# A change to a kernel

A Trainium2 kernel in raw Bass. Each change is traced through the code before it is run; then its result is given, and at the end why.

## The inputs

The reference program's inputs, by name, type and shape:

~~~text
x: float32 [16, 512, 128]
adj: float32 [512, 512]
L0_gnn_alpha_train: float32 [512]
L0_gnn_w: float32 [128, 128]
L0_gnn_d: float32 [128]
L0_gnn_fc_in_w: float32 [128, 128]
L0_gnn_fc_in_b: float32 [128]
L1_gnn_W1: float32 [128, 128]
L1_gnn_b1: float32 [128]
L1_gnn_W2: float32 [128, 128]
L1_gnn_b2: float32 [128]
~~~

## The kernel

This version passes the check below. Parts that the changes do not touch are left out, as marked.

~~~python
import math
import numpy as np
import concourse.bass as bass
from concourse import mybir
from contextlib import ExitStack
F32 = mybir.dt.float32
ALU = mybir.AluOpType
ACT = mybir.ActivationFunctionType
AX = mybir.AxisListType
P = 128
N = 512
T = N // P
D = 128
B = 16
C = B * D
STEPS = 8
BINOMIAL = [[math.comb(n, i) for i in range(STEPS + 1)] for n in range(STEPS + 1)]
DT = 1.0 / STEPS
LEAF = 16
LEVELS = [32, 64, 128, 256, 512]
EPS = 2.0 ** -24
LN_EPS = 1e-5
TINY = 1e-34
BIG = 1024.0
CHUNKS = 24
SWEEPS = 4
SMALLEST_SQUARE = 1e-36
STEEPEST = 1e18
CHAIN = 8
PANEL = 16
SPARK = 1e-16
STEP3 = 3
EULER_GROUPS = 127
EULER_UNITS = 551
STREAMS = {4: (2, 3, 5), 3: (2, 2, 4), 2: (0, 0, 1), 1: (0, 0, 0)}
BY_TENSOR = 5
NEWTON = 9
INV = 7
def shape_constants():
    p = np.arange(P)
    k = (np.arange(T)[None, :] * P + p[:, None])[:, :, None]
    c = np.arange(N)[None, None, :]
    q = np.arange(P)
    sib = np.zeros((P, INV, P))
    for s in range(INV):
        w = 1 << s
        sib[:, s] = (p[:, None] // (2 * w) == q[None] // (2 * w)) & (p[:, None] // w != q[None] // w)
    return {
        "c_ident": np.concatenate([np.eye(P), np.eye(P)[:, :1]], 1),
        "c_before": (c < k).reshape(P, T * N),
        "c_notafter": (BIG * (c <= k)).reshape(P, T * N),
        "c_iota": np.broadcast_to(np.arange(N)[None], (P, N)),
        "c_leaf": (c[:, 0] // LEAF == p[:, None]),
        "c_base": np.stack([(k[:, :, 0] // b) * b for b in LEVELS], 1).reshape(P, len(LEVELS) * T),
        "c_own": np.stack([(p[:, None] // b == q[None] // b) for b in LEVELS[:2]], 1).reshape(P, 2 * P),
        "c_sib": sib.reshape(P, INV * P),
        "c_upper": (q[None] > p[:, None]),
        "c_lower": (q[None] < p[:, None]),
        "c_eye": np.broadcast_to(np.stack([np.eye(LEAF), np.eye(LEAF)[::-1]]).reshape(1, 2 * LEAF * LEAF), (P, 2 * LEAF * LEAF)),
    }
class Chain:
    def __init__(self, eng, sem):
        self.eng, self.sem, self.n = eng, sem, 0
    def __call__(self, ins):
        self.post(ins)
        self.sync()
    def post(self, ins):
        ins.then_inc(self.sem, 1)
        self.n += 1
    def sync(self):
        self.eng.wait_ge(self.sem, self.n)
    def mark(self, ins):
        self.post(ins)
        return self.n
    def wait(self, number):
        self.eng.wait_ge(self.sem, number)
    def restart(self):
        self.sync()
        self.eng.sem_clear(self.sem)
        self.n = 0
def take(eng, sem):
    eng.wait_ge(sem, 1)
    eng.sem_clear(sem)
def wide(ap, n):
    return ap.unsqueeze(2).broadcast_to([ap.shape[0], ap.shape[1], n])
def eig_gnn(nc, x, adj, alpha, w, d, fcw, fcb, W1, b1, W2, b2, consts, out, stop=99):
    ctx = ExitStack()
    with ctx:
        def sb(name, shape):
            return ctx.enter_context(nc.sbuf_tensor(name, shape, F32))
        def sem(name):
            return ctx.enter_context(nc.semaphore(name))
        ps = [ctx.enter_context(nc.psum_tensor(f"ps{i}", [P, N], F32)) for i in range(8)]
        ident = sb("ident", [P, P + 1])
        iota = sb("iota", [P, N])
        G = sb("G", [P, STEPS, P])
# ... lines 97 to 102 left out
        before = sb("before", [P, T, N])
# ... lines 104 to 123 left out
        A = sb("A", [P, T, N])
        AsT = sb("AsT", [P, T, N])
        UR = sb("UR", [P, 2 * T * N])
        U = UR[:, 0:T * N].rearrange("p (t n) -> p t n", t=T)
# ... lines 128 to 130 left out
        m1 = sb("m1", [P, T, N])
# ... lines 132 to 137 left out
        NL = N // LEAF
# ... lines 139 to 145 left out
        roots = qspace[:, 512:512 + 9 * LEAF].rearrange("p (k a b) -> p k a b", k=3, a=3)
# ... lines 147 to 233 left out
        merge_chain = sem("merge_chain")
# ... lines 235 to 278 left out
        couplings_z_ready = sem("couplings_z_ready")
        z_rows_ready = sem("z_rows_ready")
        permutation_ready = sem("permutation_ready")
        sorted_rows_ready = sem("sorted_rows_ready")
        sorted_vectors_ready = sem("sorted_vectors_ready")
        z_squares_ready = sem("z_squares_ready")
        z_roots_ready = sem("z_roots_ready")
        basis_ready = sem("basis_ready")
        basis_transposed = sem("basis_transposed")
        basis_t_stored = sem("basis_t_stored")
        square_lengths_ready = sem("square_lengths_ready")
        lengths_ready = sem("lengths_ready")
        coefficients_ready = sem("coefficients_ready")
        coefficients_transposed = sem("coefficients_transposed")
        coefficients_t_stored = sem("coefficients_t_stored")
        new_vectors_ready = sem("new_vectors_ready")
        new_vectors_stored = sem("new_vectors_stored")
        BF16 = mybir.dt.bfloat16
        lanes = sb("lanes", [P, 42, T])
        split = ctx.enter_context(nc.sbuf_tensor("split", [P, 4, 2 * T], BF16))
        blocks = sb("blocks", [P, 6, N // LEVELS[0]])
        rows = [hT[:, i * 540:i * 540 + N + 2] for i in range(15)]
        perm16 = h[:, 1, 0:T * N // 2].bitcast(BF16).rearrange("p (t n) -> p t n", t=T)
        inv = h[:, 0, :].rearrange("p (t n) -> p t n", t=T)
        prod = h[:, 2, 0:N]
        m2w = h[:, 3, :].rearrange("p (t n) -> p t n", t=T)
        U_row = h[:, 2, N:2 * N]
        own_m = h[:, 2, 2 * N:2 * N + 3 * P].rearrange("p (a b) -> p a b", a=3)
        NPART = 3
        m1w = m1[:, :, :].rearrange("p t n -> p (t n)")
        lnv = sb("lnv", [P, 4, B])
# ... lines 310 to 315 left out
        def windows(b):
            wl = max(b, P)
            return [(w, wl, range(w // P, (w + wl) // P)) for w in range(0, N, wl)]
        def window(b, j):
            wl = max(b, P)
            w0 = j * P // wl * wl
            return slice(w0, w0 + wl)
        def while_leaves_left(eng, more, ready, sweep, after=None):
            left = eng.alloc_register("leaves_left")
            eng.wait_ge(ready, 1)
            eng.sem_clear(ready)
            with eng.Fori(0, CHUNKS):
                eng.reg_load(left, more[0:1, 0:1].bitcast(mybir.dt.int32))
                with eng.If_ne(left, 0):
                    with eng.Fori(0, SWEEPS):
                        sweep()
                    if after:
                        after()
                    take(eng, ready)
        NOTE = small[:, 23:24]
        S0, RN, Q, RQ, HK, RB, SG, GT, GZ, INVB, NINVB, U1, TMP, P0, BETAQ, RB0, HAL = (small[:, i:i + 1] for i in range(17))
        NA, CY = small[:, 44:49], small[:, 50:52]
        XN, N2, AL = (NA[:, i:i + 1] for i in (2, 3, 4))
        corr, y, z, ucN, tcol, y0, acorr, yq = (c4[:, i, :] for i in range(8))
        MB, SPART, MBS = small[:, 32:33], small[:, 33:34], small[:, 34:36]
# ... lines 341 to 343 left out
        def tiles_on(k):
            return slice((k + 1) // P, T)
        def window_of(k):
            tp = (k + 1) // P
            return tp, T - tp, (k + 1) % P
        def panels():
            for kb in range(PANEL, N - 1, PANEL):
                tp, n_on, pp = window_of(kb)
                if kb + 3 + n_on < N - 1:
                    yield kb, tp, n_on
# ... lines 354 to 358 left out
        def panel_stage(k):
            kb = k - k % PANEL
            if kb in panel_at and k - kb < 3 + panel_at[kb][2]:
                return (kb, k - kb) + panel_at[kb]
            return None
        def column_of(k, tiles, s):
            return pairs[:, tiles, k, s]
# ... lines 366 to 384 left out
        def euler_units(k):
            return units_of[k]
        def product_by_tensor(k):
            return window_of(k)[1] == 1 or BY_TENSOR <= window_of(k)[1]
# ... lines 389 to 401 left out
        def place_leaf(eng, b):
            p0 = (b % per) * LEAF
            eng.dma_start(Vt[p0:p0 + LEAF, b // per, b * LEAF:(b + 1) * LEAF], Zq[b:b + 1, :, :]).then_inc(leaves_placed, 16)
        @block.sync
        def _(sp):
            sp.dma_start(m1[:, :, :], adj.rearrange("(j p) n -> p j n", p=P)).then_inc(adj_loaded, 16)
            sp.dma_start(ident[:, :], consts["c_ident"]).then_inc(tables_loaded, 16)
            sp.dma_start(lower[:, :], consts["c_lower"]).then_inc(tables_loaded, 16)
# ... lines 410 to 450 left out
        def _(pe):
# ... lines 452 to 464 left out
            def spread(bank, column, t=0):
                for j in range(t, T):
                    last = nc.tensor.transpose(bank[:, j * P:(j + 1) * P], column[:, j:j + 1].broadcast_to([P, P]),
                                               ident[:, 0:P])
                return last
            pe.wait_ge(inverse_roots_ready, 1)
            spread(ps[0], c4[:, 10, :]).then_inc(inverse_roots_row_ready, 1)
            def euler():
# ... lines 473 to 493 left out
                nc.tensor.matmul(ps[6 + n % 2][:, tile(0)], wTd[:, :], wT[:, :], start=True, stop=False)
                nc.tensor.matmul(ps[6 + n % 2][:, tile(0)], ident[:, 0:P], cI[:, :], start=False, stop=True).then_inc(euler_ready, 1)
                n += 1
                yield
# ... lines 498 to 597 left out
            def reflected_product(k):
                tp, n_on, pp = window_of(k)
                if n_on >= 2:
                    pe.wait_ge(z_ready, k + 1)
                    nc.tensor.matmul(ps[4][:, 64:65], ones[:, :], SPART, start=True, stop=True).then_inc(s_ready, 1)
                else:
                    pe.wait_ge(zq_ready, k + 1)
                    nc.tensor.matmul(ps[4][:, 64:66], z[:, 0:1].broadcast_to([P, P]), flat[:, tp, 2 * k:2 * k + 4:3],
                                     start=True, stop=True).then_inc(s_ready, 1)
            def keep_clock(halves):
                for _ in range(halves):
                    nc.tensor.matmul(ps[1][:, 0:2 * P].rearrange("p (a d) -> p a d", a=2), ident[:, 0:P],
                                     ident[:, 0:P].unsqueeze(1).broadcast_to([P, 2, P]), start=True, stop=True)
# ... lines 611 to 620 left out
                def pivot_row():
                    if npend:
                        pe.wait_ge(r_ready, k)
                        nc.tensor.matmul(ps[4][:, 0:2 * npend], over(one), flat[:, tp, 2 * first:2 * k],
                                         start=True, stop=True).then_inc(pivot_row_ready, 1)
# ... lines 626 to 716 left out
            def count_left():
                take(pe, left_ready)
                nc.tensor.matmul(ps[0][0:1, 0:1], qs[:, 8:9], ones[0:NL, 0:1], start=True, stop=True).then_inc(left_summed, 1)
# ... lines 720 to 863 left out
        def _(pool):
# ... lines 865 to 881 left out
            def preparations():
                pool.wait_ge(weights_loaded, 16 * 8)
                ts(dcol[:, :], dcol[:, :], 0.0, 1.0, ALU.max, ALU.min).then_inc(constants_ready, 1)
                pool.wait_ge(gate_ready, 1)
                yield
# ... lines 887 to 934 left out
            def products():
                z.post(tt(zcos[:, :, :], Zr[:, :, :], over_rows(cos_r), ALU.mult))
                z(nc.gpsimd.tensor_copy(znsin[:, :, :], over_rows(nsin_r)))
                tt(zsin[:, :, :], Zr[:, :, :], over_rows(nsin_r), ALU.mult).then_inc(products_ready, 1)
            def finish_rotations():
                take(pool, carry_ready)
                z(tt(Zr[:, :, 1:LEAF], carry[:, :, 1:LEAF], over_rows(cos_r)[:, :, 0:LEAF - 1], ALU.mult))
                z.post(tt(Zr[:, :, 1:LEAF], Zr[:, :, 1:LEAF], zsin[:, :, 0:LEAF - 1], ALU.subtract))
                z(nc.gpsimd.tensor_copy(Zr[:, :, 0:1], carry[:, :, 0:1]))
                z.restart()
            def sweep():
                finish_rotations()
                nc.gpsimd.tensor_copy(rots[0:1, 2, LEAF - 1:LEAF], rots[0:1, 0, LEAF - 1:LEAF]).then_inc(rotations_applied, 1)
                take(pool, rotations_ready)
                products()
# ... lines 950 to 955 left out
        def _(act):
            def layernorm_scalar(done):
                for j in range(T):
                    act.wait_ge(centred_ready, done + j + 1)
                    nc.scalar.activation(m1w[:, :], hT[:, j * C:(j + 1) * C] if done else h[:, j, :],
                                         ACT.Square).then_inc(squares_ready, 1)
                    act.wait_ge(variances_ready, done + j + 1)
                    nc.scalar.activation(lnv[:, 1, :], lnv[:, 0, :], ACT.Sqrt).then_inc(deviations_ready, 1)
            act.wait_ge(alpha_loaded, 16)
            nc.scalar.activation(c4[:, 13, :], al4[:, :], ACT.Exp, scale=-1.0).then_inc(gate_exp_ready, 1)
            act.wait_ge(degrees_ready, 1)
            nc.scalar.activation(c4[:, 9, :], c4[:, 8, :], ACT.Sqrt).then_inc(degree_roots_ready, 1)
            def euler():
                n = 0
# ... lines 970 to 1049 left out
            for k in range(N - 1):
# ... lines 1051 to 1060 left out
                act.wait_ge(dots_ready, k + 1)
                nc.scalar.activation(S0, ps[2][:, 2 * npend + 1:2 * npend + 2], ACT.Sqrt).then_inc(root_ready, 1)
                if npend:
                    nc.scalar.activation(NA, ps[2][:, 2 * npend - 2:2 * npend + 3], ACT.Copy).then_inc(root_ready, 1)
# ... lines 1065 to 1117 left out
            def sweep():
                take(act, shift_square_ready)
                nc.scalar.activation(qs[:, 1:2], qs[:, 0:1], ACT.Sqrt).then_inc(shift_root_ready, 1)
                take(act, pair_square_ready)
                nc.scalar.activation(qs[:, 3:4], qs[:, 2:3], ACT.Sqrt).then_inc(pair_root_ready, 1)
                take(act, sweep_squares_ready)
                nc.scalar.activation(roots[:, 1, :, :], roots[:, 0, :, :], ACT.Sqrt).then_inc(sweep_roots_ready, 1)
            while_leaves_left(act, more_a, more_a_ready, sweep)
            act.wait_ge(vt_zeroed, 1)
            act.wait_ge(leaf_vectors_ready, 1)
            for b in range(1, NL, 2):
                place_leaf(act, b)
            if stop <= 3:
                return
            for li, b in enumerate(LEVELS):
                act.wait_ge(z_squares_ready, li + 1)
                nc.scalar.activation(rows[9][:, 1:N + 1], rows[4][:, 1:N + 1], ACT.Sqrt).then_inc(z_roots_ready, 1)
                act.wait_ge(basis_transposed, li + 1)
                for i in range(T):
                    win = window(b, i)
                    last = nc.scalar.activation(m3[:, i, win], ps[i][:, win], ACT.Copy)
                last.then_inc(basis_t_stored, 1)
                act.wait_ge(square_lengths_ready, li + 1)
                nc.scalar.activation(lanes[:, 30, :], lanes[:, 29, :], ACT.Sqrt).then_inc(lengths_ready, 1)
                act.wait_ge(coefficients_transposed, li + 1)
                for i in range(T):
                    win = window(b, i)
                    last = nc.scalar.activation(A[:, i, win], ps[4 + i][:, win], ACT.Copy)
                last.then_inc(coefficients_t_stored, 1)
                act.wait_ge(new_vectors_ready, li + 1)
                for j in range(T):
                    win = window(b, j)
                    last = nc.scalar.activation(Vt[:, j, win], ps[j][:, win], ACT.Copy)
                last.then_inc(new_vectors_stored, 1)
            if stop <= 4:
# ... lines 1153 to 1173 left out
        def _(dve):
# ... lines 1175 to 1189 left out
            c(ts(pos, deg, 0.0, None, ALU.is_gt))
            ts(dmx, deg, TINY, None, ALU.max).then_inc(degrees_ready, 1)
            dve.wait_ge(degree_roots_ready, 1)
            c(nc.vector.reciprocal(dis, dsq))
# ... lines 1194 to 1224 left out
            def sums(out, tiles, n_on, first, npend, bank, space):
                swapped = bank[:, 0:2 * npend].rearrange("p (l s) -> p l s", s=2)[:, :, ::-1]
                if n_on == 1:
                    return h_.mark(stt(out=space[:, 0:2 * npend].rearrange("p (l s) -> p l s", s=2),
                                       in0=pairs[:, T - 1, first:first + npend, :], scalar=1.0, in1=swapped,
                                       op0=ALU.mult, op1=ALU.mult, accum_out=out[:, 0:1])), None
                mine = space[:, 0:n_on * 2 * npend]
                return h_.mark(tt(mine.rearrange("p (t l s) -> p t l s", t=n_on, s=2), pairs[:, tiles, first:first + npend, :],
                                  swapped.unsqueeze(1).broadcast_to([P, n_on, npend, 2]), ALU.mult)), mine
            def reduced(out, products, n_on):
                number, mine = products
                if n_on == 1:
                    return number
                h_.wait(number)
                return h_.mark(nc.vector.tensor_reduce(out[:, 0:n_on], mine.rearrange("p (t l) -> p t l", t=n_on), AX.X, ALU.add))
            def next_reflected(k):
# ... lines 1241 to 1245 left out
                if npend:
                    dve.wait_ge(pivot_row_ready, k)
                    h_.wait(reduced(acorr, sums(acorr, on, n_on, first, npend, ps[4], am[:, 192:384]), n_on))
                    h_(tt(a1, mat[:, on, k + 1], acorr[:, here], ALU.add))
                else:
# ... lines 1251 to 1257 left out
                if n_on > 1:
                    dve.wait_ge(zq_ready, k + 1)
                    dve.wait_ge(u_ready, k + 1)
                    stt(out=am[:, 508:508 + n_on], in0=column_of(k, on, 1), scalar=1.0, in1=column_of(k, on, 0),
                        op0=ALU.mult, op1=ALU.mult, accum_out=SPART).then_inc(z_ready, 1)
            narrow_from = next(k for k in range(N) if window_of(k)[1] == 1)
            state = {"panel": 0, "added": 0}
            def householder(k):
# ... lines 1266 to 1298 left out
                inverse = h_.mark(nc.vector.reciprocal(RB0, S0))
                h_.wait(inverse)
                dve.wait_ge(root_ready, 2 * k + 2)
                has_rn = h_.mark(stt(out=RN, in0=N2, scalar=RB0, in1=S0, op0=ALU.mult, op1=ALU.add))
                if k:
                    tb, nb, _ = window_of(k - 1)
                    dve.wait_ge(s_ready, k)
                    has_hk = h_.mark(ts(HK, ps[4][:, 64:65], RQ, -0.5, ALU.mult, ALU.mult))
                    h_.wait(has_hk)
                    has_fix = h_.mark(stt(out=ps[2][:, 2 * npend - 1:2 * npend], in0=NA[:, 0:1], scalar=HK,
                                          in1=NA[:, 1:2] if nb > 1 else ps[4][:, 65:66], op0=ALU.mult, op1=ALU.add))
# ... lines 1310 to 1312 left out
                if npend and not final:
                    dve.wait_ge(r_ready, k)
                    h_.wait(has_fix)
                    products = sums(corr, on, n_on, first, npend, ps[2], am[:, 0:192])
                h_.wait(has_rn)
                has_rb = h_.mark(nc.vector.reciprocal(RB, RN))
                if npend and not final:
# ... lines 1320 to 1322 left out
                if wide_now:
                    h_.wait(has_rb)
                    dve.wait_ge(signs_ready, 3 * k + 2)
                    stt(out=INVB, in0=P0, scalar=8.0, in1=RB, op0=ALU.mult, op1=ALU.mult).then_inc(invb_ready, 1)
                if not final:
# ... lines 1328 to 1330 left out
                    if npend:
                        h_.wait(has_corr)
                        if not wide_now:
                            dve.wait_ge(y0_ready, by_tensor[k])
# ... lines 1335 to 1338 left out
                if wide_now:
# ... lines 1340 to 1342 left out
                    stt(out=am[:, 504:504 + n_on], in0=y[:, here], scalar=1.0, in1=x_now,
                        op0=ALU.mult, op1=ALU.mult, accum_out=CY[:, 0:1]).then_inc(y_ready, 1)
                    h_.wait(has_q)
                    nc.vector.reciprocal(RQ, Q).then_inc(rq_ready, 1)
                    has_ninvb = h_.mark(stt(out=NINVB, in0=P0, scalar=-8.0, in1=RB, op0=ALU.mult, op1=ALU.mult))
                    ts(beta, RN, P0, 2.0, ALU.mult, ALU.mult).then_inc(beta_ready, 1)
# ... lines 1349 to 1351 left out
                else:
                    dve.wait_ge(signs_ready, 3 * k + 2)
                    h_.wait(has_rb)
                    has_ninvb = h_.mark(stt(out=NINVB, in0=P0, scalar=-8.0, in1=RB, op0=ALU.mult, op1=ALU.mult))
                    ts(beta, RN, P0, 2.0, ALU.mult, ALU.mult).then_inc(beta_ready, 1)
                    if final:
                        return
                    h_.wait(has_q)
                    nc.vector.reciprocal(RQ, Q).then_inc(rq_ready, 1)
                    masks = lower[:, pp:pp + 2][:, ::-1]
                    h_.wait(has_ninvb)
                    has_mb = h_.mark(tt(MBS, masks, NINVB.broadcast_to([P, 2]), ALU.mult))
                    dve.wait_ge(rq_ready, k + 1)
                    dve.wait_ge(x_ready, k + 1)
                    stt(out=ucN[:, 0:2], in0=x_now[:, 0:1].broadcast_to([P, 2]), scalar=RQ, in1=masks,
                        op0=ALU.mult, op1=ALU.mult).then_inc(ucn_ready, 1)
                    h_.wait(has_mb)
                    dve.wait_ge(y_done, k + 1)
                    has_tcol = h_.mark(stt(out=tcol[:, 0:2], in0=MBS, scalar=y[:, 0:1], in1=sparks[:, (k + 2) % P, :],
                                           op0=ALU.mult, op1=ALU.subtract))
                dve.wait_ge(cy_ready, k + 1)
                h_.wait(has_ninvb)
                has_tmp = h_.mark(stt(out=TMP, in0=NINVB, scalar=ps[3][:, 8:9], in1=ps[3][:, 9:10], op0=ALU.mult, op1=ALU.add))
                h_.wait(has_tmp)
                dve.wait_ge(ucn_ready, k + 1)
                if not wide_now:
# ... lines 1378 to 1432 left out
            def magnitude(out, x):
                return nc.vector.scalar_tensor_tensor(out=out, in0=x, scalar=-1.0, in1=x, op0=ALU.mult, op1=ALU.max)
            U32 = mybir.dt.uint32
            R = NL
# ... lines 1437 to 1456 left out
            LEFT, REV, FWD, RF = S1(8), S1(9), S1(10), S1(11)
# ... lines 1458 to 1460 left out
            D_, E_ = Dq[:, 0:LEAF], Eq[:, 0:LEAF]
# ... lines 1462 to 1472 left out
            W_ = lambda i: qw[:, i, :]
# ... lines 1474 to 1476 left out
            V_ = lambda i: qv[:, i, 1:LEAF + 1]
            NEXT = lambda i: qv[:, i, 2:LEAF + 2]
            PREV = lambda i: qv[:, i, 0:LEAF]
# ... lines 1480 to 1483 left out
            XR, ROOTS, HALVES = roots[:, 0, :, :], roots[:, 1, :, :], roots[:, 2, :, :]
# ... lines 1485 to 1501 left out
            def picked(acc, arr, onehot, scratch):
                q.post(stt(out=scratch, in0=arr, scalar=1.0, in1=onehot, op0=ALU.mult, op1=ALU.mult, accum_out=acc))
            DL, _, EL, DL1, DIF, E4, _, SG1, SG2, DEN, TWO, NTWO, MR = (S1(i) for i in range(12, 25))
            NSIG = S1(25)
# ... lines 1506 to 1583 left out
            def pivots():
                for n, i in enumerate(range(LEAF - 2, -1, -1)):
                    inverse = q.mark(nc.vector.reciprocal(at(TV, i + 1), at(QV if n else AV, i + 1)))
                    two_by_two(2 * n)
                    q.wait(inverse)
                    pivot = q.mark(stt(out=at(QV, i), in0=at(TV, i + 1), scalar=at(NB, i), in1=at(AV, i),
                                       op0=ALU.mult, op1=ALU.add))
                    two_by_two(2 * n + 1)
                    q.wait(pivot)
            def sweep():
# ... lines 1594 to 1663 left out
                q(tt(XR[:, 2, :], XR[:, 2, :], PREV(BQ), ALU.add))
                ts(XR, XR, TINY, None, ALU.max).then_inc(sweep_squares_ready, 1)
                q(nc.vector.copy_predicated(V_(GN), wm(ohl), NSIG.broadcast_to([R, LEAF])))
                q.post(tt(V_(DN), V_(GAM), V_(GN), ALU.subtract))
# ... lines 1668 to 1688 left out
            def count_left():
                nc.vector.tensor_copy(S1(62), S1(61)).then_inc(left_ready, 1)
                take(dve, left_summed)
                nc.vector.tensor_copy(more_a[:, :], ps[0][0:1, 0:1]).then_inc(more_a_ready, 1)
                nc.vector.tensor_copy(more_g[:, :], ps[0][0:1, 0:1]).then_inc(more_g_ready, 1)
                nc.vector.tensor_copy(more_p[:, :], ps[0][0:1, 0:1]).then_inc(more_p_ready, 1)
                nc.vector.tensor_copy(more_d[:, :], ps[0][0:1, 0:1]).then_inc(more_d_ready, 1)
# ... lines 1696 to 1702 left out
            L = lambda i: lanes[:, i, :]
# ... lines 1704 to 1707 left out
            def own_value(dst, src):
                for j in range(T):
                    g.post(stt(out=junk[:, j * P:(j + 1) * P], in0=src[:, j * P:(j + 1) * P], scalar=1.0,
                               in1=ident[:, 0:P], op0=ALU.mult, op1=ALU.mult, accum_out=dst[:, j:j + 1]))
                g.sync()
            sg, ae2, u = qrow, am[:, 0:N], U_row
            ORG = small[:, 20:21]
            OWN, LOWOWN, OWNPEN = own_m[:, 0, :], own_m[:, 1, :], own_m[:, 2, :]
# ... lines 1716 to 1728 left out
            CHANGED = small[:, 28:29]
            changed = dve.alloc_register("changed")
            for li, b in enumerate(LEVELS):
# ... lines 1732 to 1735 left out
                if li:
                    dve.wait_ge(new_vectors_stored, li)
                g(nc.vector.memset(u[:, :], 0.0))
                g.post(nc.vector.memset(u[:, cut], 1.0))
# ... lines 1740 to 1746 left out
                nc.vector.tensor_copy(NOTE, ones[:, 0:1]).then_inc(couplings_z_ready, 1)
                dve.wait_ge(z_rows_ready, li + 1)
                bl, bz, tol, tol2 = blk(0), blk(1), blk(2), blk(3)
                zr, az, f1r, keyr = row(0), row(1), row(2), row(3)
# ... lines 1751 to 1794 left out
                nc.vector.tensor_copy(NOTE, ones[:, 0:1]).then_inc(permutation_ready, 1)
                dve.wait_ge(sorted_rows_ready, li + 1)
                zs, ds, z2, zz, w, fl, cc, pv, tau = (row(i) for i in (0, 1, 2, 4, 5, 6, 7, 8, 9))
                t1, t2, dp, rz, kp = (row(i) for i in (10, 11, 12, 13, 14))
# ... lines 1799 to 1811 left out
                def close_pairs(which):
                    g.post(tt(t1, ds, before_of(12), ALU.subtract))
                    g(tt(t2, z2, before_of(4), ALU.add))
                    g.post(tt(t1, t1, t1, ALU.mult))
                    g(tt(t2, t2, t2, ALU.mult))
                    g.post(tt(t1, t1, z2, ALU.mult))
                    g(tt(each(t2), each(t2), wide(tol2, b), ALU.mult))
                    g(tt(t1, t1, before_of(4), ALU.mult))
                    g(tt(t1, t1, t2, ALU.is_le))
                    g(tt(which, t1, pv, ALU.mult))
                def rotate_pairs():
                    g.post(nc.vector.tensor_tensor_scan(zz, fl, z2, 0.0, ALU.mult, ALU.add))
                    g(nc.vector.tensor_tensor_scan(w, fl, zd, 0.0, ALU.mult, ALU.add))
                    g(nc.vector.reciprocal(rz, zz))
                    g(tt(t1, w, rz, ALU.mult))
                    g(tt(t1, t1, ds, ALU.subtract))
                    g(tt(t1, t1, fl, ALU.mult))
                    g(tt(dp, t1, ds, ALU.add))
                    close_pairs(newfl)
                    g(tt(t1, newfl, fl, ALU.not_equal))
                    g(nc.vector.tensor_reduce(CHANGED, t1, AX.X, ALU.max))
# ... lines 1833 to 1841 left out
                nc.vector.tensor_copy(NOTE, ones[:, 0:1]).then_inc(z_squares_ready, 1)
                dve.wait_ge(z_roots_ready, li + 1)
                zsig, nss = row(5), row(8)
                g.post(tt(rz, tau, rz, ALU.mult))
# ... lines 1846 to 1853 left out
                g(tt(nss, t1, rz, ALU.mult))
                dve.wait_ge(sorted_vectors_ready, li + 1)
                scan = inv[:, 0, :]
                for r in range(T):
# ... lines 1858 to 1890 left out
                    g(nc.vector.tensor_copy(each(t1), wide(rho, b)))
                    own_value(rho4, t1)
                else:
                    for j in range(T):
                        q_ = j * P // b
                        g.post(nc.vector.tensor_copy(rho4[:, j:j + 1], ae2[:, q_ * b + b // 2 - 1:q_ * b + b // 2]))
                for j in range(T):
                    win = window(b, j)
                    g.post(nc.vector.tensor_reduce(s24[:, j:j + 1], zf2[:, win], AX.X, ALU.add))
                    g(tt(m1[:, j, win], dpen[:, win], notafter[:, j, win], ALU.add))
                    g(nc.vector.tensor_reduce(nxt4[:, j:j + 1], m1[:, j, win], AX.X, ALU.min))
                last4, nlast, g4, h4, org4, t4, lo, hi, gR, gL = (L(i) for i in range(14, 24))
                F, Fp, a_, bb, H, Hp, neg, npos, q16, x1 = (L(i) for i in (24, 25, 26, 27, 28, 29, 30, 31, 32, 33))
                right, nright, nact, sum1, sum2, far, x2, rhoH = (L(i) for i in range(34, 42))
                g(ts(last4, nxt4, BIG / 2, None, ALU.is_gt))
                g.post(ts(nlast, last4, -1.0, 1.0, ALU.mult, ALU.add))
                g(tt(g4, nxt4, d4, ALU.subtract))
                g.post(tt(x1, rho4, s24, ALU.mult))
                g(tt(g4, g4, nlast, ALU.mult))
                g.post(ts(nact, act4, -1.0, 1.0, ALU.mult, ALU.add))
                g(tt(x1, x1, last4, ALU.mult))
                g(tt(g4, g4, x1, ALU.add))
                g(tt(g4, g4, act4, ALU.mult))
                g(tt(g4, g4, nact, ALU.add))
                g(ts(h4, g4, 0.5, None, ALU.mult))
                wl = max(b, P)
                Dm = A[:, :, 0:wl]
                Rm = inv[:, :, 0:wl]
                def shifted(origin):
                    g(stt(out=far, in0=nact, scalar=-BIG / 3, in1=origin, op0=ALU.mult, op1=ALU.add))
                    for j in range(T):
                        win = window(b, j)
                        g.post(stt(out=Dm[:, j, :], in0=dall[:, win], scalar=far[:, j:j + 1], in1=pen[:, win],
                                   op0=ALU.subtract, op1=ALU.add))
                    g.sync()
                def secular(at, slope, meanwhile=lambda: None):
                    g(tt(Rm, Dm, wide(at, wl), ALU.subtract))
                    g(nc.vector.reciprocal(Rm, Rm))
                    for j in range(T):
                        g.post(stt(out=m2w[:, j, 0:wl], in0=Rm[:, j, :], scalar=1.0, in1=zf2[:, window(b, j)],
                                   op0=ALU.mult, op1=ALU.mult, accum_out=sum1[:, j:j + 1]))
                    has_sum1 = g.n
                    meanwhile()
                    if slope:
                        g.wait(has_sum1)
                        for j in range(T):
                            g.post(stt(out=m1[:, j, 0:wl], in0=Rm[:, j, :], scalar=1.0, in1=m2w[:, j, 0:wl],
                                       op0=ALU.mult, op1=ALU.mult, accum_out=sum2[:, j:j + 1]))
                    g.sync()
                    if not slope:
                        g(tt(F, sum1, rho4, ALU.mult))
                        g(ts(F, F, 1.0, None, ALU.add))
                shifted(d4)
                secular(h4, False)
                g(ts(neg, F, 0.0, None, ALU.is_lt))
                g(tt(x1, nlast, act4, ALU.mult))
                g(tt(right, neg, x1, ALU.mult))
                g.post(ts(nright, right, -1.0, 1.0, ALU.mult, ALU.add))
                g(tt(neg, neg, right, ALU.subtract))
                g.post(tt(org4, right, nxt4, ALU.mult))
                g(tt(x1, nright, d4, ALU.mult))
                g.post(tt(org4, org4, x1, ALU.add))
                g(tt(neg, neg, right, ALU.subtract))
                g.post(tt(gR, right, g4, ALU.mult))
                g.post(tt(gL, nright, g4, ALU.mult))
                g(tt(lo, h4, neg, ALU.mult))
                g.post(tt(hi, lo, h4, ALU.add))
                g(stt(out=t4, in0=h4, scalar=0.5, in1=lo, op0=ALU.mult, op1=ALU.add))
                shifted(org4)
                g(tt(gL, gL, nlast, ALU.mult))
                g(tt(gL, gL, last4, ALU.add))
                def distances():
                    g.post(tt(a_, t4, gR, ALU.add))
                    g(tt(bb, t4, nlast, ALU.mult))
                    g.post(tt(bb, gL, bb, ALU.subtract))
                    g(tt(x2, a_, nlast, ALU.mult))
                    g.post(tt(H, a_, bb, ALU.mult))
                    g(tt(x2, bb, x2, ALU.subtract))
                    g(tt(rhoH, H, rho4, ALU.mult))
                for n in range(NEWTON):
                    secular(t4, True, distances)
                    has_f = g.mark(tt(F, sum1, rho4, ALU.mult))
                    g.post(tt(Fp, sum2, rhoH, ALU.mult))
                    g.wait(has_f)
                    g(ts(F, F, 1.0, None, ALU.add))
                    has_slope = g.mark(tt(x1, x2, F, ALU.mult))
                    g.post(tt(H, H, F, ALU.mult))
                    g.wait(has_slope)
                    has_slope = g.mark(tt(Hp, x1, Fp, ALU.add))
                    g.post(ts(neg, F, 0.0, None, ALU.is_lt))
                    has_side = g.mark(ts(npos, F, 0.0, None, ALU.is_ge))
                    g.wait(has_slope)
                    has_inverse = g.mark(nc.vector.reciprocal(Hp, Hp))
                    g.wait(has_side)
                    g.post(nc.vector.copy_predicated(lo, neg.bitcast(U32), t4))
                    has_bounds = g.mark(nc.vector.copy_predicated(hi, npos.bitcast(U32), t4))
                    g.wait(has_inverse)
                    has_move = g.mark(tt(x1, H, Hp, ALU.mult))
                    g.wait(has_bounds)
                    has_gap = g.mark(tt(q16, hi, lo, ALU.subtract))
                    g.wait(has_move)
                    g.post(tt(x1, t4, x1, ALU.subtract))
                    g.wait(has_gap)
                    g.post(stt(out=neg, in0=q16, scalar=1.0 / 16, in1=neg, op0=ALU.mult, op1=ALU.mult))
                    g(stt(out=npos, in0=q16, scalar=1.0 / 16, in1=npos, op0=ALU.mult, op1=ALU.mult))
                    g.post(tt(neg, hi, neg, ALU.subtract))
                    g(tt(npos, lo, npos, ALU.add))
                    g(tt(x1, x1, neg, ALU.min))
                    g(tt(t4, x1, npos, ALU.max))
                g(tt(x1, t4, act4, ALU.mult))
                g(tt(lam[:, :], org4, x1, ALU.add))
                g(tt(Rm, Dm, wide(x1, wl), ALU.subtract))
                g(nc.vector.reciprocal(Rm, Rm))
                for j in range(T):
                    win = window(b, j)
                    g(tt(m1[:, j, win], Rm[:, j, :], zsig[:, win], ALU.mult))
                    g.post(stt(out=m2w[:, j, 0:wl], in0=m1[:, j, win], scalar=1.0, in1=m1[:, j, win],
                               op0=ALU.mult, op1=ALU.mult, accum_out=sum1[:, j:j + 1]))
                g.sync()
                ts(L(29), sum1, TINY, None, ALU.max).then_inc(square_lengths_ready, 1)
                dve.wait_ge(lengths_ready, li + 1)
                g(nc.vector.reciprocal(sum2, L(30)))
                g(tt(sum2, sum2, act4, ALU.mult))
# ... lines 2014 to 2074 left out
_INS = ["x", "adj", "L0_gnn_alpha_train", "L0_gnn_w", "L0_gnn_d", "L0_gnn_fc_in_w", "L0_gnn_fc_in_b",
        "L1_gnn_W1", "L1_gnn_b1", "L1_gnn_W2", "L1_gnn_b2"]
STOP = 99
def kernel(**inputs):
# ... lines 2079 to 2082 left out
    for name in _INS:
        a = np.ascontiguousarray(inputs[name])
        arrays[f"in_{name}"] = a
        args.append(nc.dram_tensor(f"in_{name}", a.shape, mybir.dt.from_np(a.dtype), kind="ExternalInput").ap())
    for name, table in shape_constants().items():
        a = np.ascontiguousarray(table, dtype=np.float32)
        arrays[name] = a
        consts[name] = nc.dram_tensor(name, a.shape, F32, kind="ExternalInput").ap()
    out = nc.dram_tensor("out_0", (B, N, D), F32, kind="ExternalOutput").ap()
# ... lines 2092 to 2095 left out
~~~

## The check

Each version is built for the chip and then run in the instruction-level simulator with its race detector on. The run must end, and the outputs must be finite and agree with the reference within bounds. A version can fail by a data race, a semaphore race, a deadlock, NaN or inf, wrong values, a read of memory that it has not written, or a refusal by the build. The simulator fills memory that was never written with NaN and refuses most reads of bytes that still belong to an earlier tile.

## Change 1, to the kernel above

~~~diff
--- before.py
+++ after.py
@@ -34,7 +34,8 @@
 EULER_UNITS = 551
 STREAMS = {4: (2, 3, 5), 3: (2, 2, 4), 2: (0, 0, 1), 1: (0, 0, 0)}
 BY_TENSOR = 5
-NEWTON = 9
+NEWTON = 5
+SAFE = 2.0 ** -12
 INV = 7
 def shape_constants():
     p = np.arange(P)
@@ -288,13 +289,15 @@
         basis_t_stored = sem("basis_t_stored")
         square_lengths_ready = sem("square_lengths_ready")
         lengths_ready = sem("lengths_ready")
+        discriminant_ready = sem("discriminant_ready")
+        discriminant_root_ready = sem("discriminant_root_ready")
         coefficients_ready = sem("coefficients_ready")
         coefficients_transposed = sem("coefficients_transposed")
         coefficients_t_stored = sem("coefficients_t_stored")
         new_vectors_ready = sem("new_vectors_ready")
         new_vectors_stored = sem("new_vectors_stored")
         BF16 = mybir.dt.bfloat16
-        lanes = sb("lanes", [P, 42, T])
+        lanes = sb("lanes", [P, 48, T])
         split = ctx.enter_context(nc.sbuf_tensor("split", [P, 4, 2 * T], BF16))
         blocks = sb("blocks", [P, 6, N // LEVELS[0]])
         rows = [hT[:, i * 540:i * 540 + N + 2] for i in range(15)]
@@ -1137,6 +1140,9 @@
                     win = window(b, i)
                     last = nc.scalar.activation(m3[:, i, win], ps[i][:, win], ACT.Copy)
                 last.then_inc(basis_t_stored, 1)
+                for n in range(NEWTON + 1):
+                    act.wait_ge(discriminant_ready, li * (NEWTON + 1) + n + 1)
+                    nc.scalar.activation(lanes[:, 43, :], lanes[:, 42, :], ACT.Sqrt).then_inc(discriminant_root_ready, 1)
                 act.wait_ge(square_lengths_ready, li + 1)
                 nc.scalar.activation(lanes[:, 30, :], lanes[:, 29, :], ACT.Sqrt).then_inc(lengths_ready, 1)
                 act.wait_ge(coefficients_transposed, li + 1)
@@ -1900,9 +1906,11 @@
                     g(tt(m1[:, j, win], dpen[:, win], notafter[:, j, win], ALU.add))
                     g(nc.vector.tensor_reduce(nxt4[:, j:j + 1], m1[:, j, win], AX.X, ALU.min))
                 last4, nlast, g4, h4, org4, t4, lo, hi, gR, gL = (L(i) for i in range(14, 24))
-                F, Fp, a_, bb, H, Hp, neg, npos, q16, x1 = (L(i) for i in (24, 25, 26, 27, 28, 29, 30, 31, 32, 33))
-                right, nright, nact, sum1, sum2, far, x2, rhoH = (L(i) for i in range(34, 42))
+                val, slp, a_, bb, H, inv4, neg, npos, q16, x1 = (L(i) for i in (24, 25, 26, 27, 28, 29, 30, 31, 32, 33))
+                right, nright, nact, sum1, sum2, far, x2, sum3 = (L(i) for i in range(34, 42))
+                disc, root, nlast4, side, cut_l, cut_h = (L(i) for i in range(42, 48))
                 g(ts(last4, nxt4, BIG / 2, None, ALU.is_gt))
+                g.post(ts(nlast4, last4, -4.0, 4.0, ALU.mult, ALU.add))
                 g.post(ts(nlast, last4, -1.0, 1.0, ALU.mult, ALU.add))
                 g(tt(g4, nxt4, d4, ALU.subtract))
                 g.post(tt(x1, rho4, s24, ALU.mult))
@@ -1923,80 +1931,98 @@
                         g.post(stt(out=Dm[:, j, :], in0=dall[:, win], scalar=far[:, j:j + 1], in1=pen[:, win],
                                    op0=ALU.subtract, op1=ALU.add))
                     g.sync()
-                def secular(at, slope, meanwhile=lambda: None):
+                def secular(at, left, right_gap, keep_bounds):
                     g(tt(Rm, Dm, wide(at, wl), ALU.subtract))
                     g(nc.vector.reciprocal(Rm, Rm))
                     for j in range(T):
-                        g.post(stt(out=m2w[:, j, 0:wl], in0=Rm[:, j, :], scalar=1.0, in1=zf2[:, window(b, j)],
+                        g.post(stt(out=m2w[:, j, 0:wl], in0=Rm[:, j, :], scalar=rho4[:, j:j + 1], in1=zf2[:, window(b, j)],
                                    op0=ALU.mult, op1=ALU.mult, accum_out=sum1[:, j:j + 1]))
                     has_sum1 = g.n
-                    meanwhile()
-                    if slope:
-                        g.wait(has_sum1)
-                        for j in range(T):
-                            g.post(stt(out=m1[:, j, 0:wl], in0=Rm[:, j, :], scalar=1.0, in1=m2w[:, j, 0:wl],
-                                       op0=ALU.mult, op1=ALU.mult, accum_out=sum2[:, j:j + 1]))
+                    g.post(tt(bb, at, nlast, ALU.mult))
+                    if left is not None:
+                        g.post(tt(a_, at, left, ALU.add))
+                    to_left = at if left is None else a_
+                    g.wait(has_sum1)
+                    for j in range(T):
+                        g.post(stt(out=m1[:, j, 0:wl], in0=Rm[:, j, :], scalar=1.0, in1=m2w[:, j, 0:wl],
+                                   op0=ALU.mult, op1=ALU.mult, accum_out=sum2[:, j:j + 1]))
+                    has_sum2 = g.n
+                    has_side = g.mark(ts(neg, sum1, -1.0, None, ALU.is_lt))
+                    g.post(ts(npos, sum1, -1.0, None, ALU.is_ge))
+                    g.post(tt(bb, right_gap, bb, ALU.subtract))
+                    has_left = g.mark(tt(x2, to_left, nlast, ALU.mult))
+                    g.wait(has_sum2)
+                    for j in range(T):
+                        g.post(stt(out=m1[:, j, 0:wl], in0=Rm[:, j, :], scalar=1.0, in1=m1[:, j, 0:wl],
+                                   op0=ALU.mult, op1=ALU.mult, accum_out=sum3[:, j:j + 1]))
+                    has_sum3 = g.n
+                    g.wait(has_left)
+                    g.post(tt(H, to_left, bb, ALU.mult))
+                    has_distances = g.mark(tt(x2, bb, x2, ALU.subtract))
+                    g.wait(has_side)
+                    if keep_bounds:
+                        g.post(nc.vector.copy_predicated(lo, neg.bitcast(U32), at))
+                        has_bounds = g.mark(nc.vector.copy_predicated(hi, npos.bitcast(U32), at))
+                    g.wait(has_distances)
+                    g.post(stt(out=val, in0=sum1, scalar=1.0, in1=H, op0=ALU.add, op1=ALU.mult))
+                    g.post(stt(out=slp, in0=sum1, scalar=1.0, in1=x2, op0=ALU.add, op1=ALU.mult))
+                    g.post(tt(x1, H, sum2, ALU.mult))
+                    has_products = g.mark(tt(x2, x2, sum2, ALU.mult))
+                    g.wait(has_sum3)
+                    g.post(tt(sum3, H, sum3, ALU.mult))
+                    g.wait(has_products)
+                    has_slope = g.mark(tt(slp, slp, x1, ALU.add))
+                    g.post(tt(inv4, val, nlast4, ALU.mult))
                     g.sync()
-                    if not slope:
-                        g(tt(F, sum1, rho4, ALU.mult))
-                        g(ts(F, F, 1.0, None, ALU.add))
+                    g(tt(x2, x2, sum3, ALU.add))
+                    g.post(tt(x1, slp, slp, ALU.mult))
+                    g(stt(out=x2, in0=sum1, scalar=1.0, in1=x2, op0=ALU.add, op1=ALU.subtract))
+                    g(tt(x2, x2, inv4, ALU.mult))
+                    g(tt(x1, x1, x2, ALU.add))
+                    ts(disc, x1, 0.0, None, ALU.max).then_inc(discriminant_ready, 1)
+                def moved(at, roots):
+                    dve.wait_ge(discriminant_root_ready, roots)
+                    g(tt(x1, slp, root, ALU.add))
+                    g(ts(x1, x1, TINY, None, ALU.max))
+                    g(nc.vector.reciprocal(x1, x1))
+                    g(tt(x1, val, x1, ALU.mult))
+                    g(stt(out=x1, in0=x1, scalar=-2.0, in1=at, op0=ALU.mult, op1=ALU.add))
+                roots_so_far = li * (NEWTON + 1)
                 shifted(d4)
-                secular(h4, False)
-                g(ts(neg, F, 0.0, None, ALU.is_lt))
-                g(tt(x1, nlast, act4, ALU.mult))
-                g(tt(right, neg, x1, ALU.mult))
+                g(tt(gL, g4, nlast, ALU.mult))
+                g(tt(gL, gL, last4, ALU.add))
+                secular(h4, None, gL, False)
+                g(tt(side, nlast, act4, ALU.mult))
+                g(tt(right, neg, side, ALU.mult))
                 g.post(ts(nright, right, -1.0, 1.0, ALU.mult, ALU.add))
                 g(tt(neg, neg, right, ALU.subtract))
                 g.post(tt(org4, right, nxt4, ALU.mult))
-                g(tt(x1, nright, d4, ALU.mult))
-                g.post(tt(org4, org4, x1, ALU.add))
+                g(tt(side, nright, d4, ALU.mult))
+                g.post(tt(org4, org4, side, ALU.add))
                 g(tt(neg, neg, right, ALU.subtract))
                 g.post(tt(gR, right, g4, ALU.mult))
                 g.post(tt(gL, nright, g4, ALU.mult))
                 g(tt(lo, h4, neg, ALU.mult))
                 g.post(tt(hi, lo, h4, ALU.add))
-                g(stt(out=t4, in0=h4, scalar=0.5, in1=lo, op0=ALU.mult, op1=ALU.add))
-                shifted(org4)
                 g(tt(gL, gL, nlast, ALU.mult))
                 g(tt(gL, gL, last4, ALU.add))
-                def distances():
-                    g.post(tt(a_, t4, gR, ALU.add))
-                    g(tt(bb, t4, nlast, ALU.mult))
-                    g.post(tt(bb, gL, bb, ALU.subtract))
-                    g(tt(x2, a_, nlast, ALU.mult))
-                    g.post(tt(H, a_, bb, ALU.mult))
-                    g(tt(x2, bb, x2, ALU.subtract))
-                    g(tt(rhoH, H, rho4, ALU.mult))
+                g.post(stt(out=cut_l, in0=h4, scalar=SAFE, in1=lo, op0=ALU.mult, op1=ALU.add))
+                g(stt(out=cut_h, in0=h4, scalar=-SAFE, in1=hi, op0=ALU.mult, op1=ALU.add))
+                shifted(org4)
+                moved(h4, roots_so_far + 1)
+                g(tt(x1, x1, gR, ALU.subtract))
+                g(tt(x1, x1, cut_h, ALU.min))
+                g(tt(t4, x1, cut_l, ALU.max))
                 for n in range(NEWTON):
-                    secular(t4, True, distances)
-                    has_f = g.mark(tt(F, sum1, rho4, ALU.mult))
-                    g.post(tt(Fp, sum2, rhoH, ALU.mult))
-                    g.wait(has_f)
-                    g(ts(F, F, 1.0, None, ALU.add))
-                    has_slope = g.mark(tt(x1, x2, F, ALU.mult))
-                    g.post(tt(H, H, F, ALU.mult))
-                    g.wait(has_slope)
-                    has_slope = g.mark(tt(Hp, x1, Fp, ALU.add))
-                    g.post(ts(neg, F, 0.0, None, ALU.is_lt))
-                    has_side = g.mark(ts(npos, F, 0.0, None, ALU.is_ge))
-                    g.wait(has_slope)
-                    has_inverse = g.mark(nc.vector.reciprocal(Hp, Hp))
-                    g.wait(has_side)
-                    g.post(nc.vector.copy_predicated(lo, neg.bitcast(U32), t4))
-                    has_bounds = g.mark(nc.vector.copy_predicated(hi, npos.bitcast(U32), t4))
-                    g.wait(has_inverse)
-                    has_move = g.mark(tt(x1, H, Hp, ALU.mult))
-                    g.wait(has_bounds)
-                    has_gap = g.mark(tt(q16, hi, lo, ALU.subtract))
-                    g.wait(has_move)
-                    g.post(tt(x1, t4, x1, ALU.subtract))
-                    g.wait(has_gap)
-                    g.post(stt(out=neg, in0=q16, scalar=1.0 / 16, in1=neg, op0=ALU.mult, op1=ALU.mult))
-                    g(stt(out=npos, in0=q16, scalar=1.0 / 16, in1=npos, op0=ALU.mult, op1=ALU.mult))
-                    g.post(tt(neg, hi, neg, ALU.subtract))
-                    g(tt(npos, lo, npos, ALU.add))
-                    g(tt(x1, x1, neg, ALU.min))
-                    g(tt(t4, x1, npos, ALU.max))
+                    secular(t4, gR, gL, True)
+                    g(tt(q16, hi, lo, ALU.subtract))
+                    g.post(stt(out=neg, in0=q16, scalar=SAFE, in1=neg, op0=ALU.mult, op1=ALU.mult))
+                    g(stt(out=npos, in0=q16, scalar=SAFE, in1=npos, op0=ALU.mult, op1=ALU.mult))
+                    g.post(tt(cut_h, hi, neg, ALU.subtract))
+                    g.post(tt(cut_l, lo, npos, ALU.add))
+                    moved(t4, roots_so_far + n + 2)
+                    g(tt(x1, x1, cut_h, ALU.min))
+                    g(tt(t4, x1, cut_l, ALU.max))
                 g(tt(x1, t4, act4, ALU.mult))
                 g(tt(lam[:, :], org4, x1, ALU.add))
                 g(tt(Rm, Dm, wide(x1, wl), ALU.subtract))
~~~

### Trace

1. Hunks in order.
- `NEWTON` 9 to 5; new constant `SAFE`.
- Two new semaphores, `discriminant_ready` and `discriminant_root_ready`.
- `lanes` grows from 42 to 48 rows (6 × 4 × 4 = 96 bytes per partition).
- ACT gains six waits and six Sqrt per level, `lanes[:, 42]` into `lanes[:, 43]`.
- Lanes renamed; new `disc, root, nlast4, side, cut_l, cut_h` = lanes 42 to 47; a posted write of `nlast4`.
- `secular` is rewritten with `g.post/mark/wait`; `moved` is new; the start and the loop are rewritten. Lanes touched include `bb, a_, x2, H, val, slp, x1, sum1..3, neg, npos, lo, hi`, plus `m1`, `m2w`.

2. Do the semaphore counts match? `secular` is called 1 + 5 = 6 times per level, each ending in one increment of `discriminant_ready`. Level 0: ACT waits for 1..6; DVE waits on `discriminant_root_ready` for 1 (`roots_so_far + 1`), then n + 2 = 2..6. Level 2: ACT 13..18, DVE 13, then 14..18. Level 4: 25..30 on both. DVE issues increment m + 1 only after `moved` has waited for root m, so each value is met by one increment.

3. Can ACT's position block DVE? The new waits follow `basis_transposed` and precede `square_lengths_ready`. In the passing code ACT must pass `basis_transposed` before it gives `lengths_ready`. The lines that lead to `basis_transposed` are left out: the PE code and DVE lines 1858 to 1890, 2014 on. The printed DVE order has the `scan` loop before the secular part, and ACT's order `basis_t_stored`, then `lengths_ready`, agrees with it. No cycle follows from the printed lines.

4. Cross-engine data. `disc` is written with the increment that ACT waits on. The next write of `disc` comes after `dve.wait_ge(discriminant_root_ready, ...)`, so ACT's read is finished. ACT overwrites `root` after the next `discriminant_ready`; DVE's read `g(tt(x1, slp, root, ALU.add))` was synced long before. Both lanes are written before they are read.

5. `nlast4`: posted after `g(ts(last4...))`, covered by the sync in `g(tt(g4, nxt4, d4...))`. First read is in `secular`. Ordered.

6. What a mark means. `mark` returns the count after posting; `wait(number)` waits for that count. The Trainium skill, page "PSUM — Partial Sum Buffer", states that the VectorE queue is strict FIFO and that an update attached to an engine instruction fires on its completion. So a wait for count c covers the posts numbered up to c, and none above it. The Trainium skill, page "VectorE: DVE Perf Modes", warns that a read after a write on the same engine needs a semaphore; program order does not make it safe.

7. Numbering inside `secular`, with c0 the count after `g(reciprocal(Rm, Rm))`, loop case (`left` = `gR`).
- Posts c0+1..c0+4: the four `sum1` instructions; `has_sum1` = c0+4.
- c0+5: `g.post(tt(bb, at, nlast, ALU.mult))`, writes lane 27.
- c0+6: `g.post(tt(a_, at, left, ALU.add))`, writes lane 26.
- `g.wait(has_sum1)`: waits for c0+4.
- c0+7..c0+10: `sum2`; they read `m2w` and `Rm`, both covered. `has_sum2` = c0+10.
- c0+11, c0+12: `neg`, `npos` read `sum1`, covered.
- c0+13: `g.post(tt(bb, right_gap, bb, ALU.subtract))` reads and writes `bb`.
- c0+14: `tt(x2, to_left, nlast, ALU.mult)` reads `a_`.

8. Does any wait lie between the write of `bb` at c0+5 and its read at c0+13? The only wait in that stretch is `g.wait(has_sum1)`. `has_sum1 = g.n` is taken before the `bb` post, so it stands for c0+4. `g.wait(has_sum2)` would cover c0+5, but it is issued after c0+13 and c0+14. `has_side` is only marked there, and waited on later. The read of `bb` therefore has no semaphore order after its writer. The passing code closed the same pair: `g(tt(bb, t4, nlast, ALU.mult))` synced before `g.post(tt(bb, gL, bb, ...))`; that sync left with `distances`.

9. First call, `secular(h4, None, gL, False)`: no `a_` post, so `bb` is written at c0+5, `sum2` takes c0+6..c0+9, `neg` and `npos` c0+10 and c0+11, and the read of `bb` is c0+12. The last wait is again c0+4. The unordered pair appears at level 0, in the first call, and in all 30 calls. From the second call on, `a_` (c0+6) read at c0+14 has the same gap. Six instructions sit between writer and reader, and the Vector page reports that an intervening op removed stale reads in its measurement, so the values could be right on the chip; the kernel's own `Chain` discipline, a wait before every dependent read, indicates that the detector asks for the semaphore edge, which is missing.

10. Remaining waits in `secular`.
- `sum3` instructions read and write `m1` after `g.wait(has_sum2)`: covered.
- `H` and `x2` read `bb`, `a_`, `x2` after `g.wait(has_left)` (c0+14): covered.
- `g.wait(has_side)` is c0+11 and `npos` is c0+12, but `has_left` already covered it before `copy_predicated`.
- `val`, `slp`, `x1`, `x2` follow `g.wait(has_distances)`. `tt(x2, x2, sum2)` overwrites `x2` two posts after `slp` reads it, a write after a read with no wait, a second and weaker suspect later in the same call.
- `tt(sum3, H, sum3)` follows `g.wait(has_sum3)`; `slp` and `inv4` follow `has_products`; `g.sync()` covers the tail.

11. After `secular`. The write of `disc` reads `x1` and is not on the chain; in the first call `side` replaces `x1`, and `moved` rewrites `x1` only after the root wait, which implies the `disc` instruction completed. `cut_h` and `cut_l` are posted before `moved`, whose first `g(...)` syncs them. In the start sequence `right`, `nright`, `org4`, `lo`, `hi`, `gR`, `gL` are each synced by a `g(...)` before use. `slp` and `val` survive `shifted(org4)`, which writes only `far` and `Dm`.

12. Operands and numbers. `scalar=rho4[:, j:j + 1]` is a [128, 1] fp32 pointer scalar, the form used by `far[:, j:j + 1]`; `rho4` is written in the printed lines before the `s24` loop and synced there or, for `b` of 128 and above, by the first `g(...)` in that loop. `disc` is clamped at 0 before Sqrt, and the denominator at `TINY`; `val` times 1e34 could overflow. Whether five steps converge cannot be settled by reading. Two extra semaphores are small against the 256 on the core, of which some are reserved; the total in use is in left-out lines.

13. Weighing. The unordered read of `bb` is structural, independent of data, and met in the first `secular` call of level 0, ahead of the `a_` and `x2` pairs and of any convergence error or overflow. Counts and cross-engine orders close. The forecast is a data race on lane 27 of `lanes`, between `tt(bb, at, nlast)` and `tt(bb, right_gap, bb)`; if the detector accepts that distance on one engine, a pass or wrong values come next.

Verdict before the run: it fails with a data race (chance of passing: 14 in 100).

### Result

The version failed with a data race.

~~~text
RaceCondition: Single-core race (core 0)
READ(lanes) without proper synchronization with prior op WRITE(lanes) which is DVE instruction #18458, but this READ is only synchronized with DVE instructions through #18457.
Prior Instruction I-57547 : DVE TensorTensor out=[dt.float32@lanes_set+108:[[192, 128], [1, 4]]] in=[dt.float32@lanes_set+68:[[192, 128], [1, 4]], dt.float32@lanes_set+60:[[192, 128], [1, 4]]] op=AluOpType.mult  update:S[merge_chain]++1
Current Instruction I-57555 : DVE TensorTensor out=[dt.float32@lanes_set+108:[[192, 128], [1, 4]]] in=[dt.float32@lanes_set+92:[[192, 128], [1, 4]], dt.float32@lanes_set+108:[[192, 128], [1, 4]]] op=AluOpType.subtract  update:S[merge_chain]++1
~~~

## Trying a fix

Steps 8 and 9 found it: #18458 writes `bb` (offset 108, lane 27) from `h4` (68) and `nlast` (60), while I-57555 is synchronized only through #18457. A sync after both early posts also covers `a_`; writing step 10's `x2` product to `a_` removes that overwrite.

~~~diff
--- before.py
+++ after.py
@@ -1938,10 +1938,9 @@
                         g.post(stt(out=m2w[:, j, 0:wl], in0=Rm[:, j, :], scalar=rho4[:, j:j + 1], in1=zf2[:, window(b, j)],
                                    op0=ALU.mult, op1=ALU.mult, accum_out=sum1[:, j:j + 1]))
-                    has_sum1 = g.n
                     g.post(tt(bb, at, nlast, ALU.mult))
                     if left is not None:
                         g.post(tt(a_, at, left, ALU.add))
                     to_left = at if left is None else a_
-                    g.wait(has_sum1)
+                    g.sync()
                     for j in range(T):
                         g.post(stt(out=m1[:, j, 0:wl], in0=Rm[:, j, :], scalar=1.0, in1=m2w[:, j, 0:wl],
@@ -1968,5 +1967,5 @@
                     g.post(stt(out=slp, in0=sum1, scalar=1.0, in1=x2, op0=ALU.add, op1=ALU.mult))
                     g.post(tt(x1, H, sum2, ALU.mult))
-                    has_products = g.mark(tt(x2, x2, sum2, ALU.mult))
+                    has_products = g.mark(tt(a_, x2, sum2, ALU.mult))
                     g.wait(has_sum3)
                     g.post(tt(sum3, H, sum3, ALU.mult))
@@ -1975,5 +1974,5 @@
                     g.post(tt(inv4, val, nlast4, ALU.mult))
                     g.sync()
-                    g(tt(x2, x2, sum3, ALU.add))
+                    g(tt(x2, a_, sum3, ALU.add))
                     g.post(tt(x1, slp, slp, ALU.mult))
                     g(stt(out=x2, in0=sum1, scalar=1.0, in1=x2, op0=ALU.add, op1=ALU.subtract))
~~~

The sync counts the `bb` post and, where present, the `a_` post, so both later reads are ordered in every call. Lane `a_` is free once `H` is formed, and `g.sync()` orders its product before the sum. No increment or space is added. The remaining risk is numerical: five steps may converge too little, or a squared slope may overflow. The synchronization otherwise closes, so a pass is more likely than not. Chance of passing: 82 in 100.

The patched version passed the check.

The run confirms that the patched version passes, without a run on a chip. The sync cures the unordered reads of `bb` and `a_` and keeps the change. It gives up letting the `sum2` instructions start before those two posts complete; a wait just before `tt(bb, right_gap, bb)` would keep that overlap. The move of the `x2` product to `a_` was not tested alone, so no run shows that it was needed.

## Why change 1 failed

The rule that decides fits the message: a DVE read needs a semaphore wait that reaches its DVE writer, or an explicit drain between the two. The passing kernel had it, since `g(tt(bb, t4, nlast, ALU.mult))` synced before the subtraction.

On the chip, the Trainium skill, "VectorE: DVE Perf Modes", measured stale same-engine reads between consecutive ops and found that one intervening DVE op removes them. Six posts lie between this pair, so likely only the checker objects; not run on a chip.

The trace in hindsight. Step 8 decided it, on the numbering of step 7; step 9 placed it in the first call, and both hold on this pair. Step 9 is wrong on two side points. The first call of every level posts no `a_`, so the gap on `a_` is in the 25 loop calls, not in every call from the second on. In a loop call seven instructions, not six, lie between writer and reader, for `bb` and for `a_`.

Step 3 rested on left-out PE and DVE lines; step 9 inferred the detector's rule from `Chain`, and the message confirms it.

The patched version ran to its end with the counts of step 2 unchanged and its values within bounds, which settles for the check's input the convergence that step 12 left open. The read of `a_` from step 9 is covered by the same sync. The suspect of step 10, the overwrite of `x2` after the read by `slp`, was removed in the same patch.

To carry over. When synced `g(...)` calls become `g.post` with counted waits, number the posts and check for each read that a wait issued before it names a count at or above its writer's. A count taken with `g.n` does not cover posts made after it.
